# Attention unit on the tensor engine: issue order of the score matmuls, row-maxima matmuls and probability-weighting matmuls within each key tile

A Trainium2 kernel in raw Bass, reviewed for correctness before it was run.

## The reference

~~~python
import numpy as np
import jax
import jax.numpy as jnp
def _softmax(x, axis=-1):
    return jax.nn.softmax(x, axis=axis)
def _gelu(x):
    return jax.nn.gelu(x, approximate=True)
def _silu(x):
    return jax.nn.silu(x)
def _sigmoid(x):
    return jax.nn.sigmoid(x)
def _layernorm(x, axis=-1, eps=1e-05):
    m = jnp.mean(x, axis=axis, keepdims=True)
    v = jnp.var(x, axis=axis, keepdims=True)
    return (x - m) / jnp.sqrt(v + eps)
def _scatter_add(tgt, idx, src, axis=0):
    return tgt.at[idx].add(src)
def _segment_sum(src, seg, n):
    return jax.ops.segment_sum(src, seg, n)
kernel_name = 'mk_adaln_d2_jaxref_r8_3ee3b4'
def setup_inputs(seed: int=0):
    np.random.seed(seed)
    _w = jnp.asarray
    def _L0_attn_setup():
        import math
        import jax, jax.numpy as jnp
        import numpy as np
        B, N, D, H = (8, 128, 256, 16)
        d = D // H
        key = jax.random.key(seed)
        ks = jax.random.split(key, 4)
        scale = 1.0 / math.sqrt(D)
        x = jax.random.normal(ks[0], (B, N, D), dtype=jnp.float32)
        Wq = jax.random.normal(ks[1], (D, D), dtype=jnp.float32) * scale
        Wk = jax.random.normal(ks[2], (D, D), dtype=jnp.float32) * scale
        Wv = jax.random.normal(ks[3], (D, D), dtype=jnp.float32) * scale
        bq = jnp.zeros((D,), dtype=jnp.float32)
        bk = jnp.zeros((D,), dtype=jnp.float32)
        bv = jnp.zeros((D,), dtype=jnp.float32)
        return {'x': x, 'Wq': Wq, 'bq': bq, 'Wk': Wk, 'bk': bk, 'Wv': Wv, 'bv': bv}
    _L0_attn_in = _L0_attn_setup()
    def _L0_ffn_setup():
        import jax, jax.numpy as jnp
        import numpy as np
        B, S, H, I, E, TOP_K, NS = (2, 256, 256, 176, 8, 2, 2)
        SI = I * NS
        INIT = 0.02
        key = jax.random.key(seed)
        ks = jax.random.split(key, 9)
        f32 = jnp.float32
        return {'hidden_states': jax.random.normal(ks[0], (B, S, H), f32), 'router_w': jax.random.normal(ks[1], (E, H), f32) * INIT, 'gate_w': jax.random.normal(ks[2], (E, H, I), f32) * INIT, 'up_w': jax.random.normal(ks[3], (E, H, I), f32) * INIT, 'down_w': jax.random.normal(ks[4], (E, I, H), f32) * INIT, 's_gate_w': jax.random.normal(ks[5], (H, SI), f32) * INIT, 's_gate_b': jnp.zeros((SI,), f32), 's_up_w': jax.random.normal(ks[6], (H, SI), f32) * INIT, 's_up_b': jnp.zeros((SI,), f32), 's_down_w': jax.random.normal(ks[7], (SI, H), f32) * INIT, 's_down_b': jnp.zeros((H,), f32)}
    _L0_ffn_in = _L0_ffn_setup()
    _L0_c = _w((lambda *s: np.random.randn(*s).astype(np.float32) * 0.05)(1, 256))
    _L0_wmod = _w((lambda *s: np.random.randn(*s).astype(np.float32) * 0.05)(256, 6 * 256) * 256 ** (-0.5))
    def _L1_attn_setup():
        import jax, jax.numpy as jnp
        import numpy as np
        import math
        D = 32
        N = 256
        B = 8
        N_PLUS_1 = 256
        key = jax.random.key(seed)
        k1, k2, k3, k4, k5 = jax.random.split(key, 5)
        scale = 1.0 / math.sqrt(D)
        return {'Z_in': jax.random.normal(k1, (B, D + 1, N), dtype=jnp.float32), 'A_l': jax.random.normal(k2, (D, D), dtype=jnp.float32) * scale, 'r_l': jax.random.normal(k3, (1,), dtype=jnp.float32), 'B_l': jax.random.normal(k4, (D, D), dtype=jnp.float32) * scale, 'C_l': jax.random.normal(k5, (D, D), dtype=jnp.float32) * scale}
    _L1_attn_in = _L1_attn_setup()
    def _L1_ffn_setup():
        import jax, jax.numpy as jnp
        import numpy as np
        def binarize_weight(w):
            alpha = jnp.mean(jnp.abs(w), axis=tuple(range(1, w.ndim)), keepdims=True)
            bw = jnp.where(w >= 0, 1.0, -1.0) * alpha
            return jax.lax.stop_gradient(bw - w) + w
        key = jax.random.key(seed)
        k1, k2, k3 = jax.random.split(key, 3)
        in_features, out_features = (256, 256)
        x = jax.random.normal(k1, (8, 256, in_features), dtype=jnp.float32)
        std = np.sqrt(2.0 / out_features).astype(np.float32)
        weight = jax.random.normal(k2, (out_features, in_features), dtype=jnp.float32) * std
        bias = jax.random.normal(k3, (out_features,), dtype=jnp.float32) * 0.01
        return {'x': x, 'weight': weight, 'bias': bias}
    _L1_ffn_in = _L1_ffn_setup()
    _L1_c = _w((lambda *s: np.random.randn(*s).astype(np.float32) * 0.05)(1, 256))
    _L1_wmod = _w((lambda *s: np.random.randn(*s).astype(np.float32) * 0.05)(256, 6 * 256) * 256 ** (-0.5))
    _d = {'L0_attn_x': _L0_attn_in['x'], 'L0_attn_Wq': _L0_attn_in['Wq'], 'L0_attn_bq': _L0_attn_in['bq'], 'L0_attn_Wk': _L0_attn_in['Wk'], 'L0_attn_bk': _L0_attn_in['bk'], 'L0_attn_Wv': _L0_attn_in['Wv'], 'L0_attn_bv': _L0_attn_in['bv'], 'L0_ffn_router_w': _L0_ffn_in['router_w'], 'L0_ffn_gate_w': _L0_ffn_in['gate_w'], 'L0_ffn_up_w': _L0_ffn_in['up_w'], 'L0_ffn_down_w': _L0_ffn_in['down_w'], 'L0_ffn_s_gate_w': _L0_ffn_in['s_gate_w'], 'L0_ffn_s_gate_b': _L0_ffn_in['s_gate_b'], 'L0_ffn_s_up_w': _L0_ffn_in['s_up_w'], 'L0_ffn_s_up_b': _L0_ffn_in['s_up_b'], 'L0_ffn_s_down_w': _L0_ffn_in['s_down_w'], 'L0_ffn_s_down_b': _L0_ffn_in['s_down_b'], 'L0_c': _L0_c, 'L0_wmod': _L0_wmod, 'L1_attn_A_l': _L1_attn_in['A_l'], 'L1_attn_r_l': _L1_attn_in['r_l'], 'L1_attn_B_l': _L1_attn_in['B_l'], 'L1_attn_C_l': _L1_attn_in['C_l'], 'L1_ffn_weight': _L1_ffn_in['weight'], 'L1_ffn_bias': _L1_ffn_in['bias'], 'L1_c': _L1_c, 'L1_wmod': _L1_wmod}
    _x0 = _d['L0_attn_x']
    _d['L0_attn_x'] = jax.random.normal(jax.random.fold_in(jax.random.key(seed), 1), (1, 2048, 256), dtype=_x0.dtype)
    del _x0
    return _d
def reference(L0_attn_x, L0_attn_Wq, L0_attn_bq, L0_attn_Wk, L0_attn_bk, L0_attn_Wv, L0_attn_bv, L0_ffn_router_w, L0_ffn_gate_w, L0_ffn_up_w, L0_ffn_down_w, L0_ffn_s_gate_w, L0_ffn_s_gate_b, L0_ffn_s_up_w, L0_ffn_s_up_b, L0_ffn_s_down_w, L0_ffn_s_down_b, L0_c, L0_wmod, L1_attn_A_l, L1_attn_r_l, L1_attn_B_l, L1_attn_C_l, L1_ffn_weight, L1_ffn_bias, L1_c, L1_wmod):
    def _L0_attn_ref(x, Wq, bq, Wk, bk, Wv, bv):
        import math
        import jax, jax.numpy as jnp
        import numpy as np
        B, N, D, H = (8, 128, 256, 16)
        d = D // H
        Bn, Nn, Dn = x.shape
        q = (x @ Wq + bq).reshape(Bn, Nn, H, d)
        k = (x @ Wk + bk).reshape(Bn, Nn, H, d)
        v = (x @ Wv + bv).reshape(Bn, Nn, H, d)
        scores = jnp.einsum('bnhd,bmhd->bnmh', q, k) / math.sqrt(d)
        att = jax.nn.softmax(scores, axis=2)
        attval = jnp.einsum('bnmh,bmhd->bnhd', att, v).reshape(Bn, Nn, Dn)
        return attval + x
    def _L0_ffn_ref(hidden_states, router_w, gate_w, up_w, down_w, s_gate_w, s_gate_b, s_up_w, s_up_b, s_down_w, s_down_b):
        import jax, jax.numpy as jnp
        import numpy as np
        B, S, H, I, E, TOP_K, NS = (2, 256, 256, 176, 8, 2, 2)
        SI = I * NS
        INIT = 0.02
        b, s, h = hidden_states.shape
        x = hidden_states.reshape(-1, h)
        T = x.shape[0]
        num_experts = router_w.shape[0]
        logits = x @ router_w.T
        probs = jax.nn.softmax(logits.astype(jnp.float32), axis=-1)
        topk_w, topk_idx = jax.lax.top_k(probs, TOP_K)
        topk_w = topk_w / jnp.sum(topk_w, axis=-1, keepdims=True)
        combine = jnp.zeros((T, num_experts), probs.dtype)
        combine = combine.at[jnp.arange(T)[:, None], topk_idx].add(topk_w)
        def expert_step(acc, ws):
            gw, uw, dw, ce = ws
            out = jax.nn.silu(x @ gw) * (x @ uw) @ dw
            return (acc + ce[:, None].astype(out.dtype) * out, None)
        moe_out, _ = jax.lax.scan(expert_step, jnp.zeros_like(x), (gate_w, up_w, down_w, combine.T))
        shared = jax.nn.silu(x @ s_gate_w + s_gate_b) * (x @ s_up_w + s_up_b) @ s_down_w + s_down_b
        return (moe_out + shared).reshape(b, s, h)
    def _L1_attn_ref(Z_in, A_l, r_l, B_l, C_l):
        import jax, jax.numpy as jnp
        import numpy as np
        import math
        D = 32
        N = 256
        B = 8
        N_PLUS_1 = 256
        X = Z_in[:, :D, :]
        Y = Z_in[:, D:, :]
        U = jnp.einsum('ij,bjn->bin', B_l, X)
        W = jnp.einsum('ij,bjn->bin', C_l, X)
        scores = jnp.einsum('bdn,bdm->bnm', U, W)
        att = jax.nn.relu(scores)
        att = att.at[:, N_PLUS_1 - 1, N_PLUS_1 - 1].set(0.0)
        X_att = jnp.einsum('bdn,bnm->bdm', X, att)
        X_out = X + jnp.einsum('ij,bjm->bim', A_l, X_att)
        Y_out = Y + r_l * jnp.einsum('bdn,bnm->bdm', Y, att)
        return jnp.concatenate([X_out, Y_out], axis=1)
    def _L1_ffn_ref(x, weight, bias):
        import jax, jax.numpy as jnp
        import numpy as np
        def binarize_weight(w):
            alpha = jnp.mean(jnp.abs(w), axis=tuple(range(1, w.ndim)), keepdims=True)
            bw = jnp.where(w >= 0, 1.0, -1.0) * alpha
            return jax.lax.stop_gradient(bw - w) + w
        bw = binarize_weight(weight)
        return jnp.einsum('bsi,oi->bso', x, bw) + bias
    x = L0_attn_x
    mod = (_silu(L0_c) @ L0_wmod).reshape(L0_c.shape[0], 6, 1, -1)
    sa, ca, ga, sb, cb, gb = (mod[:, 0], mod[:, 1], mod[:, 2], mod[:, 3], mod[:, 4], mod[:, 5])
    ga = (2 * (ga >= 0) - 1) * jnp.maximum(jnp.abs(ga), 0.25)
    gb = (2 * (gb >= 0) - 1) * jnp.maximum(jnp.abs(gb), 0.25)
    h = _layernorm(x, axis=-1) * (1 + ca) + sa
    x = x + ga * _L0_attn_ref(h, L0_attn_Wq, L0_attn_bq, L0_attn_Wk, L0_attn_bk, L0_attn_Wv, L0_attn_bv)
    h = _layernorm(x, axis=-1) * (1 + cb) + sb
    x = x + gb * _L0_ffn_ref(h, L0_ffn_router_w, L0_ffn_gate_w, L0_ffn_up_w, L0_ffn_down_w, L0_ffn_s_gate_w, L0_ffn_s_gate_b, L0_ffn_s_up_w, L0_ffn_s_up_b, L0_ffn_s_down_w, L0_ffn_s_down_b)
    mod = (_silu(L1_c) @ L1_wmod).reshape(L1_c.shape[0], 6, 1, -1)
    sa, ca, ga, sb, cb, gb = (mod[:, 0], mod[:, 1], mod[:, 2], mod[:, 3], mod[:, 4], mod[:, 5])
    ga = (2 * (ga >= 0) - 1) * jnp.maximum(jnp.abs(ga), 0.25)
    gb = (2 * (gb >= 0) - 1) * jnp.maximum(jnp.abs(gb), 0.25)
    h = _layernorm(x, axis=-1) * (1 + ca) + sa
    x = x + ga * _L1_attn_ref(h, L1_attn_A_l, L1_attn_r_l, L1_attn_B_l, L1_attn_C_l)
    h = _layernorm(x, axis=-1) * (1 + cb) + sb
    x = x + gb * _L1_ffn_ref(h, L1_ffn_weight, L1_ffn_bias)
    return x
_drawn_inputs = setup_inputs
def setup_inputs(seed=0):
    import zlib
    import numpy as np
    out = dict(_drawn_inputs(seed))
    spreads = {'L0_attn_bq': (0.0, 0.8),
     'L0_attn_bk': (0.0, 2.0),
     'L0_attn_bv': (0.0, 0.1),
     'L0_ffn_s_gate_b': (0.0, 0.8),
     'L0_ffn_s_up_b': (0.0, 0.8),
     'L0_ffn_s_down_b': (0.0, 0.431)}
    factors = {'L0_ffn_router_w': 8.0,
     'L0_ffn_gate_w': 8.0,
     'L0_ffn_up_w': 8.0,
     'L0_ffn_down_w': 8.0,
     'L0_ffn_s_gate_w': 6.185,
     'L0_ffn_s_up_w': 6.212,
     'L0_ffn_s_down_w': 6.019,
     'L1_ffn_weight': 3.994,
     'L1_ffn_bias': 200.0}
    for name, (base, spread) in spreads.items():
        noise = np.random.default_rng([zlib.crc32(name.encode()), seed]).standard_normal(out[name].shape)
        drawn = base * np.exp(spread * noise) if base else spread * noise
        out[name] = jnp.asarray(drawn.astype(out[name].dtype))
    for name, factor in factors.items():
        out[name] = (out[name] * factor).astype(out[name].dtype)
    return out
~~~

## The kernel before

This version passed the check below.

Parts that the change does not touch are left out, as marked.

~~~python
from contextlib import ExitStack
import concourse.bass as bass
import numpy as np
from concourse import mybir
F32 = mybir.dt.float32
BF16 = mybir.dt.bfloat16
F32R = mybir.dt.float32r
ALU = mybir.AluOpType
ACT = mybir.ActivationFunctionType
AX = mybir.AxisListType
P = 128
T, D = 2048, 256
KT = D // P
NT = T // P
CH = 512
NC = T // CH
TPC = CH // P
H, DH = 16, 16
G = 4
NG = H // G
NU = NC * NG
MT = T // P
HALF = 64
BLK = 3
KR = BLK * DH
NM = 2
Q_PART = (0, 0, 1)
K_PART = (0, 1, 0)
HP = H // 2
GP = G // 2
LOADS = 2 * BLK
MAX_LOADS = 2 * NM
SLOTS = 6
VW = 32
E, I, SI = 8, 176, 352
IE = E * I // P
IA = E * I + SI
NI = -(-IA // P)
LAST = IA - (NI - 1) * P
DX = 32
CR = 32
EARLY = 4
DOWN_PIECES = [(P, EARLY, 9), (P, 9, NI - 1), (LAST, NI - 1, NI)]
UP_PIECES = (0, EARLY, 9)
EPS = 1e-5
LEAD = 5
PROJECTIONS = [("k", 0), ("k", 1), ("q", 0), ("k", 2), ("k", 3), ("q", 1), ("q", 2), ("q", 3)]
ITEMS = [(which, c, ft) for which, c in PROJECTIONS for ft in range(KT)]
EASY = 10
FILL = [("v", 0), ("v", 1), ("i", 10), ("i", 11)] + [("v", i) for i in range(2, 8)] + [("i", n) for n in range(12, 16)]
AHEAD = 2
BEFORE = 13
TURN_MAX = MT + 1 - LEAD
MI = G * TPC
def build(nc, x_in, wq, bq, wk, bk, wv, bv, routerT, gate_w, up_w, down_w, sg_w, sg_b, su_w, su_b,
# ... lines 56 to 69 left out
    with ctx:
# ... lines 71 to 78 left out
        GCA, GSA, GA, GB = range(4)
# ... lines 80 to 122 left out
        W_B = KT * IA * 4
        SPARE = H * T * 2 // 4
# ... lines 125 to 158 left out
        RGA = 4
# ... lines 160 to 171 left out
        ps = ctx.enter_context(nc.psum_tensor("ps", [P, 8, CH], F32))
        names = {}
        def sem(name):
            names[name] = ctx.enter_context(nc.semaphore(name))
# ... lines 176 to 220 left out
        kd = nc.dram_tensor("k_parts", (2, D, T), F32, kind="Internal").ap()
        qd = nc.dram_tensor("q_parts", (2, D, T), F32, kind="Internal").ap()
# ... lines 223 to 233 left out
        END = TPC * (NC - 1)
# ... lines 235 to 281 left out
            def store_items(lo, hi):
                for n in range(lo, hi):
                    which, c, ft = ITEMS[n]
                    if n < EASY:
                        sp.wait_ge(lo_s, n + 1)
                    else:
                        sp.wait_ge(lo2_s, n - EASY + 1)
                    sp.dma_start((kd if which == "k" else qd)[:, P * ft:P * (ft + 1), CH * c:CH * (c + 1)]
                                 .rearrange("a p n -> p a n"), halves_of(n).bitcast(F32)).then_inc(slot_out[n % SLOTS], 16)
            def items_of(which, chunks, ft):
                return [n for n, (w, c, f) in enumerate(ITEMS) if w == which and c in chunks and f == ft]
            store_items(0, EASY - 1)
            stored(sp, items_of("q", (0,), 0))
            load_q(0, 0)
            stored(sp, items_of("k", range(NC), 0))
            load_k(0, kst_in[0])
            store_items(EASY - 1, EASY)
            load_k(1, kst_in[1])
            sp.wait_ge(q_in, 16 * LOADS)
            load_q(1, 0)
            stored(sp, items_of("k", range(NC), 1))
            stored(sp, items_of("q", (0,), 1))
            sp.wait_ge(q_in, 16 * LOADS * 2)
            load_k(2, kst_in[2])
            load_k(3, kst_in[2])
            store_items(EASY, max(n for which, n in FILL[:BEFORE] if which == "i") + 1)
            sp.wait_ge(nm_s, 1)
            store_max(0)
            store_items(min(n for which, n in FILL[BEFORE:] if which == "i"), len(ITEMS))
            sp.wait_ge(nm_in, 16 * MAX_LOADS)
            for v in range(2, G):
                load_q(v, 0)
                sp.wait_ge(q_in, 16 * LOADS * (v + 1))
                sp.wait_ge(nm_s, v)
                store_max(v - 1)
                sp.wait_ge(nm_in, 16 * MAX_LOADS * v)
            for v in range(G, NU):
                c, g = v // NG, v % NG
                if v == G:
                    stored(sp, range(len(ITEMS) - SLOTS, len(ITEMS)))
                sp.wait_ge(sc_ps, G * MT * (v - NG + 1))
                load_q(g, c)
                sp.wait_ge(q_in, 16 * LOADS * (v + 1))
                sp.wait_ge(nm_s, v)
                store_max((v - 1) % NG)
                sp.wait_ge(nm_in, 16 * MAX_LOADS * v)
                if v == G:
                    load_gate_up(wg_raw, gate_w, sg_w, ffw_in[0])
            sp.wait_ge(nm_s, NU)
            store_max(NG - 1)
            sp.wait_ge(sc_ps, G * MT * (NU - 2))
            load_gate_up(wu_raw, up_w, su_w, ffw_in[1])
            sp.wait_ge(sc_ps, G * MT * (NU - 1))
            sp.dma_start(wd_raw[:, 0:IE, :], down_w.rearrange("e i d -> (e i) d").rearrange("(t p) d -> p t d", p=P)
                         ).then_inc(ffw_in[2], 16)
            sp.dma_start(wd_raw[:, IE:NI - 1, :], sd_w[0:(NI - 1 - IE) * P, :].rearrange("(t p) d -> p t d", p=P)
                         ).then_inc(ffw_in[2], 16)
            sp.dma_start(wd_raw[0:LAST, NI - 1, :], sd_w[(NI - 1 - IE) * P:SI, :]).then_inc(ffw_in[2], 16)
            sp.wait_ge(pv_s, MT * NU)
            sp.dma_start(wmod1_sb[:], wmod1.rearrange("(k p) n -> p k n", p=P)).then_inc(mod1_in, 16)
            sp.wait_ge(row_ps, 3)
            sp.dma_start(sdb_row[:], sd_b.unsqueeze(0).to_broadcast([P, D])).then_inc(l1_in, 16)
            sp.dma_start(b1_row[:], b1.unsqueeze(0).to_broadcast([P, D])).then_inc(l1_in, 16)
            sp.dma_start(w1_sb[:], w1.rearrange("(k p) n -> p k n", p=P)).then_inc(l1_in, 16)
            for c in range(NC - 1):
                sp.wait_ge(f_s, 2 * (c + 1))
                sp.dma_start(out_v[:, TPC * c:TPC * (c + 1), :], x[:, TPC * c:TPC * (c + 1), :]).then_inc(out_s, 16)
            for h in range(2):
                sp.wait_ge(e_f, h + 1)
                sp.dma_start(out_v[:, half_tiles(h), :], x[:, half_tiles(h), :]).then_inc(out_s, 16)
            sp.wait_ge(out_s, 16 * (NC + 1))
        @block.tensor
        def _(pe):
            def mod_columns(n, wmod_n, bank, cols):
                for j in cols:
                    for k in range(KT):
                        last = nc.tensor.matmul(ps[:, bank, j:j + 1], wmod_n[:, k, P * j:P * (j + 1)],
                                                c_sil[n][:, k:k + 1], start=k == 0, stop=k == KT - 1)
                last.then_inc(mcol_ps, 1)
            def mod_row(wmod_n, cb_n, j, bank):
                for k in range(KT):
                    last = nc.tensor.matmul(ps[:, bank, :], cb_n[:, k, :], wmod_n[:, k, CH * j:CH * (j + 1)],
                                            start=k == 0, stop=k == KT - 1)
                return last
            def transposes(n, c):
                q = ln(n, c)
                pe.wait_ge(xh_s, TPC * (q + 1))
                pe.wait_ge(hT_s, KT * q)
                for ft in range(KT):
                    for j in range(TPC):
                        last = nc.tensor.transpose(ps[:, ft, P * j:P * (j + 1)],
                                                   xh[:, q % 2, j, P * ft:P * (ft + 1)], ident[:])
                    last.then_inc(tr_ps, 1)
            def project(n, ks=range(2)):
                which, c, ft = ITEMS[n]
                w = wk_sb if which == "k" else wq_sb
                if 0 in ks:
                    pe.wait_ge(hT_s, KT * (c + 1))
                    if n - 2 >= EASY:
                        pe.wait_ge(q32_s, n - 1 - EASY)
                    elif n >= 2:
                        pe.wait_ge(lo_s, n - 1)
                for k in ks:
                    last = nc.tensor.matmul(ps[:, 4 + n % 2, :], w[:, k, P * ft:P * (ft + 1)],
                                            hT[:, k, CH * c:CH * (c + 1)], start=k == 0, stop=k == KT - 1)
                if 1 in ks:
                    last.then_inc(proj_ps, 1)
            def project_v(i, parts=range(2)):
                if i >= 2 and 0 in parts:
                    pe.wait_ge(v_s, i - 1)
                for j in parts:
                    for k in range(KT):
                        last = nc.tensor.matmul(ps[:, 6 + i % 2, D * j:D * (j + 1)],
                                                hT[:, k, P * (2 * i + j):P * (2 * i + j + 1)], wv_sb[:, k, :],
                                                start=k == 0, stop=k == KT - 1)
                if 1 in parts:
                    last.then_inc(v_ps, 1)
            def fill(i, parts=range(2)):
                which, n = FILL[i]
                if which == "v":
                    project_v(n, parts)
                else:
                    project(n, parts)
            pe.wait_ge(consts, 1)
            transposes(0, 0)
            pe.wait_ge(mod_a, 16)
            pe.wait_ge(c_ready, 1)
            mod_columns(0, wmod_sb, 7, range(4))
            transposes(0, 1)
            pe.wait_ge(wqk_in, 32)
            project(0)
            project(1)
            transposes(0, 2)
            for n in range(2, 6):
                project(n)
            transposes(0, 3)
            for n in range(6, EASY):
                project(n)
            pe.wait_ge(mod_in, 32)
            pe.wait_ge(cb_ready, 1)
            pe.wait_ge(hT_s, KT * NC)
            for j in range(3):
                last = mod_row(wmod_sb, cb, j, j)
            last.then_inc(mrow_ps, 1)
            pe.wait_ge(mcol_ready, 1)
            mod_columns(0, wmod_sb, 7, range(6, 10))
            pe.wait_ge(wv_in, 32)
            pe.wait_ge(mcol_ready, 2)
            for i in range(AHEAD):
                fill(i)
            def maxima(g, i, p, n):
                if not isinstance(n, int) or n >= 2:
                    pe.wait_ge(mx_read, n - 1)
                a, j, m = i // (2 * TPC), i // 2 % TPC, 2 * (i % 2) + p
                for b in range(2):
                    rows = slice(HALF * b, HALF * b + KR)
                    last = nc.tensor.matmul(ps[:, 2 * p + b, :], qst[rows, g, a, P * j:P * (j + 1)],
                                            kst[rows, GP * g + a, CH * m:CH * (m + 1)], start=True, stop=True)
                last.then_inc(mx_ps, 1)
            def max_row(v, bank):
                pe.wait_ge(nmx_s, v + 1)
                nc.tensor.transpose(ps[0:MI, bank, 0:P], nmx[:], ident[:]).then_inc(nmT_ps, 1)
            def unit(u, g, ahead, first=False, beside=None, banks=(4, 5, 6)):
                pe.wait_ge(nm_in, (u + 1) * (16 * MAX_LOADS))
                for t in range(MT):
                    run = (t + LEAD < MI and ahead >= 1) or (t + LEAD >= MI and ahead >= 2)
                    nxt = t + LEAD < MI
                    i = (t + LEAD) % MI
                    v, vg = (u + 1, (g + 1) % NG) if nxt else (u + 2, (g + 2) % NG)
                    if run and i == 0:
                        pe.wait_ge(q_in, (u + 3) * (16 * LOADS))
                    pairs = v * (2 * MI) + 2 * i
                    late = t == 4 and not first
                    def score(k):
                        n = G * t + k
                        bank = banks[n % len(banks)]
                        turn_max = k == 2 and t == TURN_MAX and ahead >= 1
                        if n >= len(banks):
                            pe.wait_ge(p_s, u * (G * MT) + n - len(banks) + 1)
                        elif n == 0 and not first:
                            pe.wait_ge(p_s, u * (G * MT))
                        if turn_max:
                            max_row(u + 1, bank)
                            pe.wait_ge(nmT_s, u + 2)
                        rows = slice(HALF * (k % 2), HALF * (k % 2) + KR + NM)
                        nc.tensor.matmul(ps[:, bank, :], kst[rows, GP * g + k // 2, P * t:P * (t + 1)],
                                         qst[rows, g, k // 2, :], start=True, stop=True).then_inc(sc_ps, 1)
                    def next_maxima(p):
                        if run:
                            if late and p == 0:
                                pe.wait_ge(oT_s, u)
                            maxima(vg, i, p, pairs + p)
                    def weigh_before():
                        if t == 0 and not first:
                            weigh((g - 1) % NG, MT - 1)
                        if t >= 1:
                            if t == 1 and not first:
                                pe.wait_ge(o_s, u)
                            weigh(g, t - 1)
                    score(0)
                    if late:
                        score(1)
                        score(2)
                        next_maxima(0)
                        next_maxima(1)
                    else:
                        next_maxima(0)
                        score(1)
                        score(2)
                        next_maxima(1)
                    score(3)
                    weigh_before()
                    if t == 3 and not first:
                        pe.wait_ge(o_s, u)
                        if ahead >= 1:
                            pe.wait_ge(mx_read, pairs + 1)
                        for j in range(TPC):
                            last = nc.tensor.transpose(ps[:, 0, P * j:P * (j + 1)], o_sb[:, P * j:P * (j + 1)], ident[:])
                        last.then_inc(oT_ps, 1)
                    if beside:
                        beside(t)
            def weigh(g, t):
                for k in range(G):
                    last = nc.tensor.matmul(ps[VW * k:VW * (k + 1), 7, :], vp[:, t, G * g + k, :], prob[:, t % 2, k, :],
                                            start=t == 0, stop=t == MT - 1)
                last.then_inc(pv_s, 1)
            def fill_beside(i, p):
                f = AHEAD + i // 3 * 2 + i % 3
                if i % 3 < 2 and f < len(FILL):
                    fill(f, (p,))
            pe.wait_ge(kst_in[0], 16 * LOADS)
            pe.wait_ge(q_in, 16 * LOADS)
            pe.wait_ge(mrow_read, 1)
            for i in range(MI):
                for p in range(2):
                    maxima(0, i, p, 2 * i + p)
                    fill_beside(i, p)
            pe.wait_ge(mx_read, 2 * MI)
            max_row(0, 2)
            pe.wait_ge(kst_in[1], 16 * LOADS)
            pe.wait_ge(q_in, 16 * LOADS * 2)
            for i in range(LEAD):
                for p in range(2):
                    if i == 0 and p == 1:
                        pe.wait_ge(nmT_s, 1)
                    maxima(1, i, p, 2 * MI + 2 * i + p)
                    fill_beside(MI + i, p)
            pe.wait_ge(vb_s, MT // 2)
            pe.wait_ge(vconst, 1)
            pe.wait_ge(kst_one, 16 * MAX_LOADS)
            pe.wait_ge(q32_s, len(ITEMS) - EASY)
            pe.wait_ge(kst_in[2], 32 * LOADS)
            unit(0, 0, 2, first=True)
            with pe.Fori(0, NC - 1) as c:
                for g in range(1, NG + 1):
                    unit(c * NG + g, g % NG, 2)
            def turn(q, ft, bank):
                pe.wait_ge(xh_s, TPC * (q + 1))
                for j in range(TPC):
                    last = nc.tensor.transpose(ps[:, bank, P * j:P * (j + 1)], xh1[:, j, P * ft:P * (ft + 1)], ident[:])
                last.then_inc(tr_ps, 1)
            def turn1(c, ft):
                if c or ft:
                    pe.wait_ge(h_full_s, KT * c + ft)
                turn(ln(1, c), ft, 1)
            def hT_pair(part, k, c):
                return (hT_hi[:, k, bass.ts(c, CH)], hT_lo[:, bass.ds((c * KT + k) * CH, CH)])[part]
            def logits(c, bank, col):
                pe.wait_ge(h_lo_s, KT * (c + 1))
                pe.wait_ge(rw_s, 2)
                for j in range(TPC):
                    n = 0
                    for k in range(KT):
                        lo_at = (c * KT + k) * CH + P * j
                        for a, b in ((hT_hi[:, k, CH * c + P * j:CH * c + P * (j + 1)], rw_hi),
                                     (hT_hi[:, k, CH * c + P * j:CH * c + P * (j + 1)], rw_lo),
                                     (hT_lo[:, lo_at:lo_at + P], rw_hi)):
                            last = nc.tensor.matmul(ps[:, bank, col + E * j:col + E * (j + 1)], a, b[:, k, :],
                                                    start=n == 0, stop=n == 3 * KT - 1)
                            n += 1
                last.then_inc(lg_ps, 1)
            def turn_combine(c, bank):
                pe.wait_ge(ce_s, c + 1)
                for j in range(TPC):
                    last = nc.tensor.matmul(ps[0:3 * CR, bank, P * j:P * (j + 1)],
                                            ce3[:, j, :, :].rearrange("p a e -> p (a e)"), ident_bf[:], start=True, stop=True)
                last.then_inc(ce_ps, 1)
            def combine_in_bank0(c):
                pe.wait_ge(oT_s, NU - 1)
                if c:
                    pe.wait_ge(ceT_s, c)
                turn_combine(c, 0)
            unit(NU - 3, 1, 2)
            def beside_last_but_one(t):
                if t >= 14:
                    turn1(0, t - 14)
            def beside_last(t):
                if t == 1:
                    logits(0, 2, 0)
                if t in (4, 5):
                    turn1(1, t - 4)
                if t == 5:
                    combine_in_bank0(0)
                if t == 7:
                    logits(1, 2, 32)
                if t in (9, 10):
                    turn1(2, t - 9)
                if t == 10:
                    combine_in_bank0(1)
                if t == 12:
                    logits(2, 2, 64)
            unit(NU - 2, 2, 1, beside=beside_last_but_one)
            unit(NU - 1, 3, 0, beside=beside_last, banks=(4, 5, 6, 3))
            PASSES = ((0, 0), (0, 1), (1, 0))
            def down(n, it, c_read):
                rows = P if it < NI - 1 else LAST
                if c_read is not None:
                    pe.wait_ge(y_read, c_read)
                for part, (a, b) in enumerate(((hid_hi, wd_hi), (hid_hi, wd_lo), (hid_lo, wd_hi))):
                    if part == 0:
                        pe.wait_ge(hid_hi_s, n + 1)
                    if part == 2:
                        pe.wait_ge(hid_lo_s, n + 1)
                    for j in range(TPC):
                        last = nc.tensor.matmul(ps[:, 6 + j // 2, D * (j % 2):D * (j % 2 + 1)],
                                                a[0:rows, it % 2, P * j:P * (j + 1)], b[0:rows, it, :],
                                                start=it == 0 and part == 0 and j % 2 == 0,
                                                stop=it == NI - 1 and part == 2, skip_group_check=True)
                last.then_inc(hid_used, 1)
            def hidden(w, b, c, it):
                rows = P if it < NI - 1 else LAST
                m = 0
                for k in range(KT):
                    for wp, hp in PASSES:
                        last = nc.tensor.matmul(ps[0:rows, b + it % 2, :], w[wp][:, k, P * it:P * it + rows],
                                                hT_pair(hp, k, c), start=m == 0, stop=m == 3 * KT - 1)
                        m += 1
                return last
            pe.wait_ge(wg_s, 2 * KT)
            pe.wait_ge(ceT_s, NC - 2)
            pe.wait_ge(h_full_s, KT * (NC - 1))
            hidden((wg_hi, wg_lo), 0, 0, 0).then_inc(g_ps, 1)
            pe.wait_ge(p_s, NU * G * MT)
            weigh(NG - 1, MT - 1)
            hidden((wg_hi, wg_lo), 0, 0, 1).then_inc(g_ps, 1)
            pe.wait_ge(o_s, NU)
            for j in range(TPC):
                last = nc.tensor.transpose(ps[:, 5, P * j:P * (j + 1)], o_sb[:, P * j:P * (j + 1)], ident[:])
            last.then_inc(oT_ps, 1)
            def chunk(c, beside, first=False):
                for it in range(NI):
                    n = c * NI + it
                    if not (first and it < 2):
                        pe.wait_ge(t_s, n - 1)
                    if not (first and it < 2):
                        hidden((wg_hi, wg_lo), 0, c, it).then_inc(g_ps, 1)
                    if first and it in UP_PIECES:
                        pe.wait_ge(wu_s, UP_PIECES.index(it) + 1)
                    hidden((wu_hi, wu_lo), 2, c, it).then_inc(u_ps, 1)
                    if it < IE:
                        if first and it == 0:
                            pe.wait_ge(ceT_s, 1)
                            pe.wait_ge(sel_s, 1)
                        else:
                            pe.wait_ge(full_s, c * IE + it)
                        nc.tensor.matmul(ps[:, 4, :], sel[:, P * it:P * (it + 1)], ceT[:, bass.ts(c, CH)],
                                         start=True, stop=True).then_inc(cb_ps, 1)
                    beside(c, it)
                    if first and it == 1:
                        pe.wait_ge(wd_s, 1)
                    if first and it == EARLY + 1:
                        pe.wait_ge(wd2_s, len(DOWN_PIECES))
                    if it >= 1:
                        down(n - 1, it - 1, c if it == 1 and not first else None)
                    elif not first:
                        down(n - 1, NI - 1, None)
            def combine2(c):
                pe.wait_ge(oT_s, NU)
                turn_combine(NC - 2, 5)
            def turn3(c, ft):
                if ft == 0:
                    pe.wait_ge(ceT_s, NC - 1)
                else:
                    pe.wait_ge(h_full_s, KT * (NC - 1) + 1)
                turn(ln(1, NC - 1), ft, 5)
            def logits3(c):
                pe.wait_ge(h_full_s, KT * NC)
                logits(NC - 1, 5, 0)
            def combine3(c):
                pe.wait_ge(lg_s, NC)
                turn_combine(NC - 1, 5)
            def row1(c, j):
                if j == 0:
                    pe.wait_ge(ceT_s, NC)
                    pe.wait_ge(mod1_in, 16)
                    pe.wait_ge(cb_ready, 2)
                else:
                    pe.wait_ge(row_s, j)
                mod_row(wmod1_sb, cb1, j, 5).then_inc(row_ps, 1)
            def beside_first(c, it):
                if it == 2:
                    combine2(c)
                if it in (5, 6):
                    turn3(c, it - 5)
                if it == 7:
                    logits3(c)
                if it == 8:
                    combine3(c)
                if it in (9, 10, 11):
                    row1(c, it - 9)
            chunk(0, beside_first, first=True)
            def l1_turn(c, n, ft):
# ... lines 694 to 811 left out
        def _(act):
# ... lines 813 to 874 left out
            def unit(u, first, ahead, exps={}, banks=(4, 5, 6)):
                for t in range(MT):
                    if t in exps:
                        router_exp(exps[t])
                    if t == 1 and not first:
                        leave_output(u - 1)
                    if t == 4 and not first:
                        leave_transposed(u - 1)
                    for k in range(G):
                        if k == 2 and t == TURN_MAX and ahead >= 1:
                            max_rows(u + 1, banks[(G * t + k) % len(banks)])
                        act.wait_ge(sc_ps, u * (G * MT) + G * t + k + 1)
                        if k == 0 and not (first and t < 2):
                            act.wait_ge(pv_s, u * MT + t - 1)
                        nc.scalar.activation(prob[:, t % 2, k, :], ps[:, banks[(G * t + k) % len(banks)], :], ACT.Exp,
# ... lines 890 to 903 left out
            def chunk(c, beside, first=False):
                for it in range(NI):
                    rows = P if it < NI - 1 else LAST
                    n = c * NI + it
                    act.wait_ge(g_ps, n + 1)
                    if not (first and it < 2):
                        act.wait_ge(t_s, n - 1)
                    nc.scalar.activation(sig[0:rows, it % 2, :], ps[0:rows, it % 2, :], ACT.Silu,
# ... lines 912 to 914 left out
                    else:
                        act.wait_ge(t_s, n + 1)
                    if not (first and it < 2):
                        act.wait_ge(hid_used, n - 1)
                    nc.scalar.activation(hid_hi[0:rows, it % 2, :], hid[0:rows, it % 2, :], ACT.Copy).then_inc(hid_hi_s, 1)
# ... lines 920 to 969 left out
        def _(dve):
# ... lines 971 to 1084 left out
            def unit(u, first, ahead, beside=None):
                for t in range(MT):
# ... lines 1087 to 1094 left out
                    if t + LEAD == MI - 1 and ahead >= 1:
                        negative_max(u + 1)
                    if t == 5 and not first:
                        invert_sums(u - 1)
                    if beside:
# ... lines 1100 to 1196 left out
            def chunk(c, beside, first=False):
                for it in range(NI):
# ... lines 1199 to 1201 left out
                    dve.wait_ge(u_ps, n + 1)
                    if not (first and it < 2):
                        dve.wait_ge(hid_lo_s, n - 1)
                    full = hid[0:rows, it % 2, :]
# ... lines 1206 to 1626 left out
def kernel(L0_attn_x, L0_attn_Wq, L0_attn_bq, L0_attn_Wk, L0_attn_bk, L0_attn_Wv, L0_attn_bv, L0_ffn_router_w,
# ... lines 1628 to 1642 left out
    for name, a in laid:
        arrays[name] = np.ascontiguousarray(a)
        args.append(nc.dram_tensor(name, arrays[name].shape, F32, kind="ExternalInput").ap())
    args.append(nc.dram_tensor("out", (T, D), F32, kind="ExternalOutput").ap())
# ... lines 1647 to 1650 left out
~~~

## The change

Within each key tile of an attention unit, the tensor engine's work is interleaved differently so that scores reach the scalar engine at a steadier pace. The weighting of the previous tile moves to just after the third score. The two maxima pairs for a later unit are spread out, one normally after the second score and the other after the fourth. The tile that must wait for the transposed output to be read (`late`) keeps its first maxima pair behind that wait, now after the weighting.

~~~diff
--- before.py
+++ after.py
@@ -478,20 +478,17 @@
                             if t == 1 and not first:
                                 pe.wait_ge(o_s, u)
                             weigh(g, t - 1)
                     score(0)
+                    score(1)
+                    if not late:
+                        next_maxima(0)
+                    score(2)
+                    weigh_before()
                     if late:
-                        score(1)
-                        score(2)
                         next_maxima(0)
-                        next_maxima(1)
-                    else:
-                        next_maxima(0)
-                        score(1)
-                        score(2)
-                        next_maxima(1)
                     score(3)
-                    weigh_before()
+                    next_maxima(1)
                     if t == 3 and not first:
                         pe.wait_ge(o_s, u)
                         if ahead >= 1:
                             pe.wait_ge(mx_read, pairs + 1)
~~~

## The check

The check is the build for the chip, then a run in the instruction-level simulator with its race detector on. The run must end, and the outputs must be finite and agree with the reference within bounds. The ways it can end:

A. it passes
B. a data race: two accesses to the same memory (SBUF, PSUM or DRAM) that nothing orders, a PSUM bank conflict among them
C. a semaphore race: a wait that different increments can meet, or an increment or clear that is not ordered with a wait and can change what the wait sees
D. deadlock or hang: instructions wait on each other for ever, whether the build finds the cycle, the simulator stops, or the run times out
E. NaN or inf turns up in an output or on the way
F. wrong values: finite, but they differ from the reference by more than the check allows
G. a read of memory that was never written or still holds another tile's data, or an access out of bounds
H. the build refuses the kernel: no space, an operand or instruction that the hardware rules do not allow, or a check of the builder such as low-precision accumulation
I. the chip stops the program with an error

## The review, before the run

The new order per tile is score 0, score 1, maxima 0 (unless `late`), score 2, `weigh_before()`, late maxima 0, score 3, maxima 1.

**Maxima banks.** `maxima` guards banks 0–3 with `pe.wait_ge(mx_read, n - 1)`. The order of n is unchanged, so each pair still waits for the pair two back. Safe.

**Output transpose at t == 3.** It writes bank 0 after `mx_read >= pairs + 1`, which means maxima 0 of this tile has been read. Maxima 1 uses banks 2 and 3. At t == 4, maxima 0 still waits for `oT_s >= u`. Safe.

**Deadlock.**
- Score 3 needs `p_s` at 4t+1 within the unit (three banks). That is the exp of score 0, already issued. The exp's own wait, `pv_s >= u*MT + t - 1`, needs only the weighting of t-2, done in the previous trip.
- At t == 1 the `o_s` wait now precedes score 3. `leave_output(u - 1)` runs on ACT before the exps of t = 1 and needs the weighting done at t = 0.
- At t == 4, `leave_transposed` needs the transposes issued at the end of t = 3.
- Maxima i = 15 is issued at t = 10, before `max_row` at t = 12 waits for `nmx_s`.

No cycle found.

**Score banks.** Each score still waits for the exp that frees its bank. `max_row` and the `nmT_s` wait stay inside score 2. Safe.

**Bank 7.** The `o_s` wait still precedes the first weighting of a unit. Safe.

**prob, written by ACT and read by `weigh`.** `weigh` contains no wait of its own. It relies on the `p_s` wait of the last score issued before it. Weighting tile t-1 reads `prob[:, (t-1) % 2, k, :]` for k = 0..3, whose exps are 4t-4 to 4t-1, so it needs `p_s >= 64u + 4t`. The wait in score k is `u * (G * MT) + n - len(banks) + 1` with n = 4t + k.

- Three banks: score 3 gives 4t+1 and score 2 gives 4t. The old place had one to spare; the new place is exactly enough. At t = 0, `p_s >= u * 64` in score 0 covers the previous unit's last tile. Every unit with the default banks is safe.
- Four banks, `unit(NU - 1, 3, 0, beside=beside_last, banks=(4, 5, 6, 3))`: score 3 gives 4t, exactly enough for the old place. Score 2 gives only 4t-1, one short.

The last unit at t = 2 shows it. Score 2 has n = 10 and waits for 7 exps. `weigh(g, 1)` with k = 3 reads `prob[:, 1, 3, :]`, which the eighth exp (n = 7) writes. The score 3 wait that would ask for 8 now comes after the read.

Other orderings could hide this.
- t = 1 is covered: `pe.wait_ge(o_s, u)` follows ACT's `leave_output`, which comes after all exps of t = 0 in ACT's order.
- At t = 2 there is no such wait. `ahead` is 0, so no maxima, `mx_read` or `nmT_s` wait runs.
- The `logits(0, 2, 0)` call at t = 1 waits for `h_lo_s` and `rw_s`; nothing visible ties these to exp 7.
- The reverse guard, `pv_s`, protects later overwrites, not this read.

The Trainium skill ("Trainium Architecture — The Big Picture") says that engines run in parallel and synchronise only through semaphores. The ACT write and the PE read are therefore unordered, and the same gap recurs in later tiles of that unit.

In time, three weighting matmuls run before the k = 3 read, so exp 7 may well finish first and the numbers come out right. The missing order is still there for a race detector. Stale probabilities would be finite, so NaN is unlikely.

Shapes, dtypes, accumulation flags and operands are unchanged.

Least trusted place: `weigh_before()` after `score(2)` under four banks.

Chances: A 8%, B 84%, C 2%, D 3%, E 0.5%, F 1.5%, G 0.5%, H 0.3%, I 0.2%.

Forecast: B

## The result

The version failed with a data race.

~~~text
RaceCondition: Single-core race (core 0)
READ(prob_92) without proper synchronization with prior op WRITE(prob_92) which is Activation instruction #1061, but this READ is only synchronized with Activation instructions through #1060.
Prior Instruction I-6255 : ACT Activation wait:S[sc_ps]>=968 out=[dt.float32@prob_92_set+3584:[[4096, 128], [1, 512]]] in=[dt.float32@ps_set+1536:[[4096, 128], [1, 512]], 0, 0.25, 0] func=ActivationFunctionType.Exp  update:S[p_s]++1
Current Instruction I-3705 :  PE Matmult out=[dt.float32@ps_set+396800:[[4096, 32], [1, 512]]] in=[dt.float32@prob_92_set+3584:[[4096, 128], [1, 512]], dt.float32@vp_97_set+992:[[8192, 128], [1, 32]]] start_tensor_calc=False stop_tensor_calc=False tile_size=(128, 32) tile_position=(0, 96)  update:S[pv_s]++1
~~~

## The repair

A later version passed the same check. Against the failing version:

~~~diff
--- before.py
+++ after.py
@@ -469,18 +469,19 @@
                     def next_maxima(p):
                         if run:
                             if late and p == 0:
                                 pe.wait_ge(oT_s, u)
                             maxima(vg, i, p, pairs + p)
                     def weigh_before():
                         if t == 0 and not first:
                             weigh((g - 1) % NG, MT - 1)
                         if t >= 1:
+                            pe.wait_ge(p_s, u * (G * MT) + G * t)
                             if t == 1 and not first:
                                 pe.wait_ge(o_s, u)
                             weigh(g, t - 1)
                     score(0)
                     score(1)
                     if not late:
                         next_maxima(0)
                     score(2)
                     weigh_before()
~~~

## Why

**The fault.** The change moved `weigh_before()` from after `score(3)` to after `score(2)`. `weigh` holds no wait of its own, so it depends on the `p_s` wait of the score issued just before it. That wait is `pe.wait_ge(p_s, u * (G * MT) + n - len(banks) + 1)` with n = 4t + k. It exists to free a score bank, and its value falls by one when the unit has one bank more.

Weighting tile t-1 reads `prob[:, (t-1) % 2, k, :]` for k = 0..3. The exps that write them are numbers 4t-4 to 4t-1 of the unit, so the read needs `p_s` at 64u + 4t.

- Three banks: score 2 waits for 64u + 4t, exactly enough. Score 3, the old place, waited for one more.
- Four banks: score 3 waited for 64u + 4t, exactly enough. Score 2 waits for 64u + 4t - 1, one short.

Only `unit(NU - 1, 3, 0, beside=beside_last, banks=(4, 5, 6, 3))` has four banks.

**The message.** NU is 16, so the last unit is u = 15 and its scores start at 960. The exp waits for `sc_ps` at 960 + 4t + k + 1. The reported 968 gives 4t + k = 7, so t = 1 and k = 3. Its input `ps_set+1536` is bank 3, which is `banks[7 % 4]`. Its output `prob_92_set+3584` is 2048 + 3·512, which is `prob[:, 1, 3, :]`.

The reader's `vp_97_set+992` is 512 + 15·32, so tile 1 and head 15: `weigh(3, 1)` with k = 3. Its `tile_position=(0, 96)` and the bank 7 output agree. That call runs at t = 2, after score 2 has waited for 960 + 10 - 4 + 1 = 967. The needed value is 968. The checker shows the same gap of one: the write is #1061, and the read is ordered only through #1060.

In this unit `ahead` is 0, so no maxima, `mx_read` or `nmT_s` wait steps in.

The report names t = 2 and not t = 1. This fits the wait on `o_s` inside `weigh_before()` at t = 1, because ACT's `leave_output` is called after the exps of t = 0. The body of `leave_output` is left out, so this part is inferred.

**The repair.** One line is added before the weighting for t >= 1: `pe.wait_ge(p_s, u * (G * MT) + G * t)`. It asks for exactly the four exps that the weighting reads, whatever the number of banks. At the failing place it waits for 960 + 8 = 968.

This cures the fault. The wait is on the semaphore that the writing activation raises (`S[p_s]++1` in the message), and it stands before the read in PE's order. For three banks it repeats the wait of score 2 and adds nothing.

At t = 0 no new wait is needed: `score(0)` already waits for `u * (G * MT)`. The final weighting, after the last unit, has its own `pe.wait_ge(p_s, NU * G * MT)`.

The moved maxima pairs have nothing to do with the fault. The repair leaves them where the change put them, and that version passed.

**Not settled.** The message printed holds one report. Later tiles of the last unit have the same shortfall unless another wait covers them, for example one inside `beside_last`. No run shows whether the values would have come out wrong.

## On a chip

The Trainium skill's "Trainium Architecture — The Big Picture" says engines run in parallel, synchronise only through semaphores, and that unsynchronised access to the same memory is a real hazard, so on a chip PE could multiply by an old tile's probabilities and give finite wrong sums. Whether the last exp would in fact lose the race is a matter of timing that nothing shown measures.

## The review in hindsight

The review named the unit, the tile, the buffer slice and the missing count before the run, and the message matches each of them. The deciding step was to stop treating the score wait as a bank guard only. It worked out what that wait leaves for the weighting under both bank counts: "Score 2 gives only 4t-1, one short." It then checked whether another wait could hide the gap, and found t = 1 covered and t = 2 open.

One remark on timing is weak: "three weighting matmuls run before the k = 3 read, so exp 7 may well finish first". It takes the four weighting matmuls as one after another. They write partitions `VW * k`, that is 0, 32, 64 and 96, which are different column tiles, and the Trainium skill ("TensorE: Matmul & The Clock Gate") says such matmuls can run concurrently. The margin may be smaller than the remark suggests. The forecast did not rest on it.

## What to carry to other kernels

When instructions are reordered, list for each moved reader the semaphore value it needs and the value that the last wait before its new place gives. A wait written to free a buffer may also be the only thing that orders a different read. If its threshold depends on a parameter such as the number of banks, redo the sum for every call, above all the one that passes another value. Giving the reader its own wait, stated in terms of what it reads, stops that order from hanging on a bank guard; the guard against the next overwrite of the buffer still has to be checked.
